# A change to a kernel

A Trainium2 kernel in raw Bass. Each change is traced through the code before it is run; then its result is given, and at the end why.

## The inputs

From the reference program:

~~~python
kernel_name = 'mk_conv_seq_d1_conv_nhwc256_r2_4ada1e'
~~~

The reference program's inputs, by name, type and shape:

~~~text
x: float32 [16, 32, 32, 128]
L0_conv_ln_gamma: float32 [128]
L0_conv_ln_beta: float32 [128]
L0_conv_mlp_w1: float32 [32, 4]
L0_conv_mlp_b1: float32 [32]
L0_conv_mlp_w2: float32 [4, 32]
L0_conv_mlp_b2: float32 [4]
L0_conv_in_w: float32 [256, 128]
L0_conv_in_b: float32 [256]
L0_conv_gru_wih_f: float32 [384, 256]
L0_conv_gru_whh_f: float32 [384, 128]
L0_conv_gru_bih_f: float32 [384]
L0_conv_gru_bhh_f: float32 [384]
L0_conv_gru_wih_b: float32 [384, 256]
L0_conv_gru_whh_b: float32 [384, 128]
L0_conv_gru_bih_b: float32 [384]
L0_conv_gru_bhh_b: float32 [384]
L0_conv_out_w: float32 [128, 256]
L0_conv_out_b: float32 [128]
~~~

## The kernel

This version passes the check below. Parts that the changes do not touch are left out, as marked.

~~~python
from contextlib import ExitStack
import concourse.bass as bass
from concourse import mybir
P = 128
B, H, WD, C = 16, 32, 32, 128
L = H * WD
DI = 2 * C
HID = 128
TB = 8
NBLK = L // TB
# ... lines 11 to 16 stand in the diff
I32 = mybir.dt.int32
ALU = mybir.AluOpType
# ... lines 19 to 26 stand in the diff
C_IND = C_ONES + P
C_END = C_IND + 2 * P
def shape_constants():
# ... lines 30 to 36 stand in the diff
    for i in range(H):
        src = min(max((i + 0.5) * (H + 2) / H - 0.5, 0.0), H + 1)
        lo = int(np.floor(src))
        w = src - lo
        for k, v in ((lo, 1.0 - w), (min(lo + 1, H + 1), w)):
            row = k - 1
            row = -row if row < 0 else (2 * (H - 1) - row if row > H - 1 else row)
            t[row, C_RESIZE + i] += v
        t[:, C_WLO + i] = 1.0 - w
        t[:, C_WHI + i] = w
        edge = 2.0 if i in (0, H - 1) else 3.0
        for k in range(4):
            t[i, C_POOLH + 4 * k + k] = edge / (9.0 * H * WD)
        t[:, C_POOLW + i] = edge
    t[:, C_ONES:C_ONES + P] = 1.0
    ind = t[:, C_IND:C_IND + 2 * P].reshape(P, TB, 2, B)
    for part in range(3):
        for d in range(2):
            ind[2 * part + d, :, d, :] = 1.0
    t[:, C_IND:C_IND + 2 * P] = ind.reshape(P, 2 * P)
    return t
def build(nc, x, gamma, beta, w1t, b1, w2t, b2, in_w, in_b, wiht, whht, bih, bhh, outwt, out_b, consts, out):
    ctx = ExitStack()
    def sb(name, shape, dt=F32):
        return ctx.enter_context(nc.sbuf_tensor(name, shape, dt))
    def sem(name):
        return ctx.enter_context(nc.semaphore(name))
    seq = sb("seq", [P, L, B])
# ... lines 65 to 82 stand in the diff
    whh = sb("whh", [P, 2, 3 * HID])
    wsplit = sb("wsplit", [P, 3, 2, 3 * HID], BF16)
    wcomb = sb("wcomb", [P, 2, 3 * HID])
    outw = sb("outw", [P, 2, C])
    brow = sb("brow", [1, 3, 2, 4 * HID])
    bsplit = sb("bsplit", [1, 3, 2 * 4 * HID + C], BF16)
    bias6 = sb("bias6", [6, 4 * HID], BF16)
    obrow = sb("obrow", [1, 2, C])
    obias = sb("obias", [3, C], BF16)
    ones3 = sb("ones3", [3, P], BF16)
    mlp1 = sb("mlp1", [4, 32])
# ... lines 94 to 101 stand in the diff
    scores = sb("scores", [4, B])
    hid1 = sb("hid1", [32, B])
    lg = sb("lg", [B, 16])
    diag = sb("diag", [B, B])
    mask = sb("mask", [P, B], I32)
    rev = sb("rev", [P, 2, TB, B])
    hist = sb("hist", [P, 2, 2, B, TB])
    state = sb("state", [P, RING, 3 * COLS])
    resid = sb("resid", [P, 2, COLS])
    low = sb("low", [P, 2, COLS], BF16)
    rpair = sb("rpair", [P, 2, 2 * COLS])
    ztrip = sb("ztrip", [P, 2, 3 * COLS])
    bank = [ctx.enter_context(nc.psum_tensor(f"bank{i}", [P, 512], F32)) for i in range(8)]
# ... lines 115 to 134 stand in the diff
    gray_mm = sem("gray_mm")
    gray_set = sem("gray_set")
    diff_mm = sem("diff_mm")
    gradh_set = sem("gradh_set")
    rows_mm = sem("rows_mm")
    gradv_set = sem("gradv_set")
    cols_set = sem("cols_set")
    pooled_set = sem("pooled_set")
# ... lines 143 to 151 left out
    select_done = sem("select_done")
# ... lines 153 to 157 left out
    update_ready = sem("update_ready")
    cand_pre = sem("cand_pre")
    cand_ready = sem("cand_ready")
    state_ready = sem("state_ready")
    resid_ready = sem("resid_ready")
    low_ready = sem("low_ready")
    neg_ready = sem("neg_ready")
# ... lines 165 to 195 stand in the diff
        def load_tiles(k, q, wait):
            if wait is not None:
                sp.wait_ge(y_used, wait)
            for kk in (k, k * -1 + (NBLK - 1)):
                sp.dma_start(tiles[:, bass.ds(kk, 1), :].rearrange("p a c -> p (a c)"),
# ... lines 201 to 206 stand in the diff
        with sp.Fori(NBLK // 4, NBLK // 2) as i:
            for q in range(2):
                for d in range(2):
                    k = i * 2 + q
                    kk = k if d == 0 else k * -1 + (NBLK - 1)
                    sp.wait_ge(y_used, i * 4 + (2 * q + d + 1))
# ... lines 213 to 242 stand in the diff
        g.memset(resid[:, :, :], 0.0).then_inc(init_done, 1)
        g.memset(low[:, :, :], 0.0).then_inc(init_done, 1)
# ... lines 245 to 251 stand in the diff
                            bsplit[0:1, k, d * 4 * HID:(d + 1) * 4 * HID]).then_inc(bias_rows, 16)
            g.dma_start(obias[k:k + 1, :], bsplit[0:1, k, 8 * HID:8 * HID + C]).then_inc(bias_rows, 16)
        def reorder(k, q, wait):
            g.wait_ge(state_ready, (k + 1) * TB)
            if wait:
                g.wait_ge(y_ready, k - 1)
            g.sem_inc(blocks_counted, 1)
            for d in range(2):
                h = state[:, q * TB:(q + 1) * TB, :].rearrange("p s (d b k) -> p s d b k", d=2, k=3)[:, :, d, :, 2]
                if d == 0:
                    ins = g.tensor_copy(hist[:, q, d], h.rearrange("p s b -> p b s"))
                else:
                    for s in range(TB):
                        ins = g.tensor_copy(hist[:, q, d, :, TB - 1 - s], h[:, s, :])
            ins.then_inc(hist_ready, 1)
        def reverse(k, q):
            for s in range(TB):
                ins = g.tensor_copy(rev[:, q, s, :], seq[:, bass.ds(k * -TB + (L - 1 - s), 1), :].rearrange("c a b -> c (a b)"))
            ins.then_inc(rev_ready, 1)
        g.wait_ge(select_done, 1)
        for q in range(2):
            reverse(q, q)
# ... lines 274 to 279 stand in the diff
                reverse(i * 2 + (q + 2), q)
        for q in range(2):
# ... lines 282 to 314 stand in the diff
        def body(base):
            for r in range(RING):
                q, s, e = r // TB, r % TB, r % 2
                turn = base + (r + 1)
                act.wait_ge(reset_pre, turn)
                act.activation(rpair[:, e, :].rearrange("p (d n k) -> p d n k", d=2, k=2)[:, :, :, 1],
                               R[q][:, s * COLS:(s + 1) * COLS].rearrange("p (d b) -> p d b", d=2), ACT.Sigmoid).then_inc(reset_ready, 1)
                act.wait_ge(update_pre, turn)
                act.activation(ztrip[:, e, :].rearrange("p (d n k) -> p d n k", d=2, k=3)[:, :, :, 2],
                               Z[q][:, s * COLS:(s + 1) * COLS].rearrange("p (d b) -> p d b", d=2), ACT.Sigmoid, scale=-1.0).then_inc(update_ready, 1)
                act.wait_ge(cand_pre, turn)
                act.activation(state[:, (r - 1) % RING, :].rearrange("p (n k) -> p n k", k=3)[:, :, 0],
                               cand[:, e * 2 * COLS:(e + 1) * 2 * COLS].rearrange("p (n k) -> p n k", k=2)[:, :, 1],
                               ACT.Tanh).then_inc(cand_ready, 1)
        body(0)
        with act.Fori(1, L // RING) as i:
            body(i * RING)
# ... lines 332 to 337 stand in the diff
                nc.tensor.matmul(bank[4 + d][:, 0:3 * HID], inw[:, k, :], wih[:, d, k, :],
                                 start=(k == 0), stop=(k == DI // P - 1))
            for k in range(DI // P):
# ... lines 341 to 367 stand in the diff
        pe.wait_ge(gradh_set, 1)
# ... lines 369 to 377 stand in the diff
        pe.wait_ge(hid_set, 1)
        nc.tensor.matmul(bank[5][0:B, 0:4], hid1[:, :], mlp2[:, :], start=True, stop=True).then_inc(logits_mm, 1)
        pe.wait_ge(diag_set, 1)
        nc.tensor.matmul(bank[4][:, 0:B], con[0:B, C_ONES:C_ONES + P], diag[:, :], start=True, stop=True).then_inc(mask_mm, 1)
        def mm(o, w, m, start=False):
            return nc.tensor.matmul(o, w, m, start=start, stop=True, skip_group_check=True)
        def nx(q):
            return NX[q][:, :].rearrange("p (s d b k) -> p s d b k", s=TB, d=2, k=2)
        def gate(banks, q):
            return banks[q][:, 0:TB * COLS].rearrange("p (s d b) -> p s d b", s=TB, d=2)
        def fill_bias(q, which):
            if which in (G_R, G_Z):
                bk = (R if which == G_R else Z)[q]
                return mm(bk[:, 0:2 * TB * B], bias6[:, which * HID:(which + 1) * HID],
                          ind[:, :], start=True)
            k = 0 if which == G_HN else 1
            return mm(NX[q][:, k::2], bias6[:, which * HID:(which + 1) * HID],
                      ind[:, :], start=(which == G_HN))
        def fill_input(q, kblk, g, d):
            src = seq[:, bass.ds(kblk * TB, TB), :] if d == 0 else rev[:, q]
            w = wcomb[:, d, g * HID:(g + 1) * HID]
            if g == G_N:
                return mm(nx(q)[:, :, d, :, 1], w, src)
            return mm(gate(R if g == G_R else Z, q)[:, :, d, :], w, src)
# ... lines 402 to 404 left out
        def fill(q, kblk, items, rev_turn=None):
            if rev_turn is not None:
# ... lines 407 to 412 left out
        def project(q, d):
            return mm(Y[:, d * C:(d + 1) * C], hist[:, q, d].rearrange("p b s -> p (b s)"), outw[:, d, :],
                      start=(d == 0))
        def project_forward(q):
            project(q, 0)
            return mm(Y[:, 0:C], ones3[:, :], obias[:, :])
        def step(base, r):
            q, s, e = r // TB, r % TB, r % 2
            prev = (r - 1) % RING
            h0 = state[:, prev, :].bitcast(BF16).rearrange("p (d b k) -> p d b k", d=2, k=6)[:, :, :, 5]
            h1 = resid[:, 1 - e, :].bitcast(BF16).rearrange("p (d b k) -> p d b k", d=2, k=2)[:, :, :, 1]
            h2 = low[:, 1 - e, :].rearrange("p (d b) -> p d b", d=2)
            def dst(g, d):
                if g == G_N:
                    return nx(q)[:, s, d, :, 0]
                return gate(R if g == G_R else Z, q)[:, s, d, :]
            def run(g, d, k, hp):
                return mm(dst(g, d), wsplit[:, k, d, g * HID:(g + 1) * HID], hp[:, d, :])
            step0 = isinstance(base, int) and base + r == 0
            if not step0:
                pe.wait_ge(state_ready, base + r)
            for g, ks in ((G_R, 3), (G_N, EARLY_N)):
                for d in range(2):
                    for k in range(ks):
                        run(g, d, k, h0)
            if not step0:
                pe.wait_ge(resid_ready, base + r)
            for d in range(2):
                for k in range(2):
                    run(G_R, d, k, h1)
            if not step0:
                pe.wait_ge(low_ready, base + r)
            for d in range(2):
                ins = run(G_R, d, 0, h2)
            ins.then_inc(reset_pre, 1)
            for d in range(2):
                for k in range(EARLY_N, 3):
                    run(G_N, d, k, h0)
                for k in range(2):
                    run(G_N, d, k, h1)
                ins = run(G_N, d, 0, h2)
            ins.then_inc(hn_ready, 1)
            for d in range(2):
                for k in range(3):
                    run(G_Z, d, k, h0)
                for k in (0, 1):
                    run(G_Z, d, k, h1)
                ins = run(G_Z, d, 0, h2)
            ins.then_inc(update_pre, 1)
        def body(base, kblk, first=False, last=False):
            for r in range(RING):
                q, s = r // TB, r % TB
                step(base, r)
                if not (last and q == 1):
                    fill(1 - q, kblk + (q + 1), FILL[s], kblk + (q + 2) if s == FIRST_BACKWARD else None)
                if s == TB - 1 and not (first and q == 0):
                    if not (first and q == 1):
                        pe.wait_ge(y_used, (kblk + (q - 1)) * 2)
                    pe.wait_ge(hist_ready, kblk + q)
                    project_forward(1 - q)
                if s == 0 and not (first and q == 0) and not (first and q == 1):
# ... lines 474 to 485 stand in the diff
        project(0, 1).then_inc(y_ready, 1)
        pe.wait_ge(y_used, 2 * (NBLK - 1))
        pe.wait_ge(hist_ready, NBLK)
        project_forward(1)
        project(1, 1).then_inc(y_ready, 1)
    @block.vector
    def _(dve):
        v = nc.vector
        links = [0]
        def link(ins):
            links[0] += 1
            ins.then_inc(link_v, 1)
# ... lines 498 to 569 stand in the diff
        link(v.tensor_tensor(gt[:, :, :], gray[:, 2:WD + 2, :], gray[:, 0:WD, :], ALU.subtract))
        absolute(gh[:, :, :], gt[:, :, :]).then_inc(gradh_set, 1)
        dve.wait_ge(gradh_set, 1)
        dve.wait_ge(diff_mm, 1)
        link(v.tensor_copy(gt[:, :, :].rearrange("h w b -> h (w b)"), bank[5][0:H, :]))
        link(absolute(gv[:, 1:WD + 1, :], gt[:, :, :]))
        link(v.tensor_copy(gv[:, 0, :], gv[:, 2, :]))
        link(v.tensor_copy(gv[:, WD + 1, :], gv[:, WD - 1, :]))
        half = WD // 2
        def weights(col, w0):
            return con[0:H, col + w0:col + w0 + half].unsqueeze(2).to_broadcast([H, half, B])
        for lo, w0 in ((0, 0), (half + 1, half)):
            dst = g4[:, 1, w0:w0 + half, :]
            link(v.tensor_tensor(gt[:, w0:w0 + half, :], gv[:, lo:lo + half, :], weights(C_WLO, w0), ALU.mult))
            link(v.tensor_tensor(dst, gv[:, lo + 1:lo + 1 + half, :], weights(C_WHI, w0), ALU.mult))
# ... lines 585 to 599 stand in the diff
        v.tensor_scalar(hid1[:, :], bank[4][0:32, 0:B], mlpb1[:, 0:1], 0.0, ALU.add, ALU.max).then_inc(hid_set, 1)
        dve.wait_ge(logits_mm, 1)
        link(v.tensor_tensor(lg[:, 0:4], bank[5][0:B, 0:4], mlpb2[:, :], ALU.add))
        link(v.tensor_reduce(lg[:, 13:14], lg[:, 0:4], AX, ALU.max))
        v.tensor_scalar(lg[:, 12:13], lg[:, 13:14], -1.0, None, ALU.mult).then_inc(logits_set, 1)
        dve.wait_ge(exp_set, 1)
        link(v.tensor_reduce(lg[:, 14:15], lg[:, 4:8], AX, ALU.add))
        link(v.reciprocal(lg[:, 15:16], lg[:, 14:15]))
        link(v.tensor_scalar(lg[:, 8:12], lg[:, 4:8], lg[:, 15:16], None, ALU.mult))
        link(v.tensor_scalar(lg[:, 4:5], lg[:, 8:9], lg[:, 9:10], None, ALU.is_lt))
        link(v.tensor_scalar(lg[:, 5:7], lg[:, 10:12], lg[:, 9:10], None, ALU.is_le))
        link(v.tensor_tensor(lg[:, 7:8], lg[:, 5:6], lg[:, 6:7], ALU.mult))
        link(v.tensor_tensor(lg[:, 7:8], lg[:, 7:8], lg[:, 4:5], ALU.mult))
        v.tensor_scalar(diag[:, :], con[0:B, C_IDENT:C_IDENT + B], lg[:, 7:8], None, ALU.mult).then_inc(diag_set, 1)
# ... lines 614 to 621 stand in the diff
            dve.wait_ge(tile_in[landed[0]], landed[1])
# ... lines 623 to 635 stand in the diff
                dve.wait_ge(neg_ready, base + r)
            v.tensor_tensor_scan(state[:, r, :], ztrip[:, e, :], state[:, prev, :], 0.0,
                                 ALU.mult, ALU.add).then_inc(state_ready, 1)
            new = state[:, r, :].rearrange("p (n k) -> p n k", k=3)
            hi = state[:, r, :].bitcast(BF16).rearrange("p (n k) -> p n k", k=6)[:, :, 5]
            dve.wait_ge(state_ready, turn)
            v.tensor_tensor(resid[:, e, :], new[:, :, 2], hi, ALU.subtract).then_inc(resid_ready, 1)
            dve.wait_ge(resid_ready, turn)
            v.tensor_tensor(low[:, e, :], resid[:, e, :],
# ... lines 645 to 654 stand in the diff
        with dve.Fori(1, NBLK // 4) as i:
            body(i * RING, i * 2, False, ((0, i * 32), (1, i * 32)))
        with dve.Fori(NBLK // 4, NBLK // 2) as i:
            body(i * RING, i * 2, False, ((0, 8 * NBLK), (1, 8 * NBLK)))
        for k in (NBLK - 2, NBLK - 1):
            for d in range(2):
                add_output(k, d, k + 1, (k % 2, 8 * NBLK))
    ctx.close()
def kernel(x, L0_conv_ln_gamma, L0_conv_ln_beta, L0_conv_mlp_w1, L0_conv_mlp_b1, L0_conv_mlp_w2, L0_conv_mlp_b2,
# ... lines 664 to 674 left out
    arrays = {
        "x": x, "gamma": column(L0_conv_ln_gamma), "beta": column(L0_conv_ln_beta),
        "w1t": turned(L0_conv_mlp_w1), "b1": column(L0_conv_mlp_b1), "w2t": turned(L0_conv_mlp_w2), "b2": np.asarray(L0_conv_mlp_b2)[None, :],
        "in_w": L0_conv_in_w, "in_b": turned(np.asarray(L0_conv_in_b).reshape(DI // P, P)),
        "wiht": turned(both(L0_conv_gru_wih_f, L0_conv_gru_wih_b)),
        "whht": turned(both(L0_conv_gru_whh_f, L0_conv_gru_whh_b)),
        "bih": both(L0_conv_gru_bih_f, L0_conv_gru_bih_b)[:, None, :],
        "bhh": both(L0_conv_gru_bhh_f, L0_conv_gru_bhh_b)[:, None, :],
        "outwt": turned(L0_conv_out_w), "out_b": np.asarray(L0_conv_out_b)[None, :], "consts": shape_constants(),
# ... lines 684 to 686 left out
    for name, a in arrays.items():
        a = np.ascontiguousarray(a)
        fed[f"in_{name}"] = a
        aps.append(nc.dram_tensor(f"in_{name}", a.shape, mybir.dt.from_np(a.dtype), kind="ExternalInput").ap())
    aps.append(nc.dram_tensor("out", (B, H, WD, C), F32, kind="ExternalOutput").ap())
# ... lines 692 to 694 left out
~~~

## The check

Each version is built for the chip and then run in the instruction-level simulator with its race detector on. The run must end, and the outputs must be finite and agree with the reference within bounds. A version can fail by a data race, a semaphore race, a deadlock, NaN or inf, wrong values, a read of memory that it has not written, or a refusal by the build. The simulator fills memory that was never written with NaN and refuses most reads of bytes that still belong to an earlier tile.

## Change 1, to the kernel above

~~~diff
--- before.py
+++ after.py
@@ -11,6 +11,9 @@
 RING = 2 * TB
 COLS = 2 * B
 TPP = L // P
+EDGE = 4 * TB
+SLOTS = 4
+JA = 2
 EPS = 1e-5
 F32 = mybir.dt.float32
 BF16 = mybir.dt.bfloat16
@@ -19,8 +22,13 @@
 ACT = mybir.ActivationFunctionType
 AX = mybir.AxisListType.X
 G_R, G_Z, G_N, G_HN = range(4)
-C_IDENT, C_SLIDE, C_DIFF, C_RESIZE, C_POOLH = 0, 128, 191, 223, 255
-C_WLO = 271
+C_IDENT = 0
+C_SELECT = C_IDENT + P
+C_MEAN = C_SELECT + P
+C_DIFF = C_MEAN + H
+C_RESIZE = C_DIFF + H
+C_POOLH = C_RESIZE + H
+C_WLO = C_POOLH + 16
 C_WHI = C_WLO + WD
 C_POOLW = C_WHI + WD
 C_ONES = C_POOLW + WD
@@ -30,7 +38,10 @@
     import numpy as np
     t = np.zeros((P, C_END), np.float32)
     t[:, C_IDENT:C_IDENT + P] = np.eye(P)
-    t[:, C_SLIDE + H - 1] = 1.0 / C
+    ppr = P // H
+    for p in range(P):
+        t[p, C_SELECT + (p % ppr) * H + p // ppr] = 1.0 / C
+    t[:, C_MEAN:C_MEAN + H] = 1.0 / C
     for i in range(1, H - 1):
         t[i + 1, C_DIFF + i] += 1.0
         t[i - 1, C_DIFF + i] -= 1.0
@@ -65,18 +76,20 @@
     big = sb("big", [P, L * B])
     seq_v = big[:, :].rearrange("c (t b) -> c t b", b=B)
     tiles = big[:, :].rearrange("p (k c) -> p k c", c=C)
-    xin = sb("xin", [P, 2, TPP, C])
-    xhat = sb("xhat", [P, 2, TPP, C])
-    stats = sb("stats", [P, 2, TPP, 6])
-    moments = sb("moments", [P, 2, TPP, 2])
-    std = sb("std", [P, 2, TPP])
-    rstd = sb("rstd", [P, 2, TPP])
-    shift = sb("shift", [P, 2, TPP])
+    xin = sb("xin", [P, SLOTS, TPP, C])
+    stats = sb("stats", [P, SLOTS, TPP, 6])
+    moments = sb("moments", [P, SLOTS, TPP, 2])
+    std = sb("std", [P, SLOTS, TPP])
+    rstd = sb("rstd", [P, SLOTS, TPP])
+    shift = sb("shift", [P, SLOTS, TPP])
+    gamma_row = sb("gamma_row", [P, C])
+    weighted = sb("weighted", [P, C])
+    gray_tok = sb("gray_tok", [P, B, TPP])
+    beta_mean = sb("beta_mean", [H, 1])
     gb = sb("gb", [P, 2])
     eps = sb("eps", [P, 1])
     con = sb("con", [P, C_END])
     ind = sb("ind", [6, 2 * P], BF16)
-    ones_bf = sb("ones_bf", [1, P], BF16)
     inw = sb("inw", [P, DI // P, C])
     inb = sb("inb", [P, DI // P])
     wih = sb("wih", [P, 2, DI // P, 3 * HID])
@@ -94,8 +107,8 @@
     mlpb1 = sb("mlpb1", [32, 1])
     mlp2 = sb("mlp2", [32, 4])
     mlpb2 = sb("mlpb2", [B, 4])
-    g4 = xin[0:H].rearrange("h q j c -> h (q j c)").rearrange("h (k w b) -> h k w b", k=4, b=B)
-    spare = xhat[0:H].rearrange("h q j c -> h (q j c)").rearrange("h (w b) -> h w b", b=B)
+    g4 = xin[0:H, 0:2].rearrange("h q j c -> h (q j c)").rearrange("h (k w b) -> h k w b", k=4, b=B)
+    spare = xin[0:H, 2:4].rearrange("h q j c -> h (q j c)").rearrange("h (w b) -> h w b", b=B)
     gray, gv, gh = spare[:, 0:WD + 2], spare[:, WD + 2:2 * WD + 4], spare[:, 2 * WD + 4:3 * WD + 4]
     gt = sb("gt", [H, WD, B])
     pooled = sb("pooled", [H, 4, B])
@@ -115,20 +128,24 @@
     R, Z, NX, Y = bank[0:2], bank[2:4], bank[4:6], bank[6]
     cand = bank[7]
     w_in = sem("w_in")
-    x_in0 = sem("x_in0")
-    x_in1 = sem("x_in1")
+    first_in = sem("first_in")
+    x_in = [sem(f"x_in{q}") for q in range(SLOTS)]
     stats_set = sem("stats_set")
     moments_set = sem("moments_set")
     std_set = sem("std_set")
     rstd_set = sem("rstd_set")
     shift_set = sem("shift_set")
-    xhat_set = sem("xhat_set")
+    xhat_act = sem("xhat_act")
+    xhat_pool = sem("xhat_pool")
+    gray_sum = sem("gray_sum")
+    beta_mm = sem("beta_mm")
+    select_rest = sem("select_rest")
+    fold_set = sem("fold_set")
+    link_g = sem("link_g")
     xT_set = sem("xT_set")
     seq_set = sem("seq_set")
-    seqv_set = sem("seqv_set")
     w_mm = sem("w_mm")
     link_v = sem("link_v")
-    bias_set = sem("bias_set")
     bias_rows = sem("bias_rows")
     cast_set = sem("cast_set")
     weights_set = sem("weights_set")
@@ -165,31 +182,61 @@
     hist_ready = sem("hist_ready")
     rev_ready = sem("rev_ready")
     images_counted = sem("images_counted")
+    tokens_counted = sem("tokens_counted")
     blocks_counted = sem("blocks_counted")
     y_ready = sem("y_ready")
     y_used = sem("y_used")
     tile_in0 = sem("tile_in0")
     tile_in1 = sem("tile_in1")
     out_done = sem("out_done")
-    x_in = (x_in0, x_in1)
     tile_in = (tile_in0, tile_in1)
     x_tok = x.rearrange("b h w c -> b (h w) c")
     out_tok = out.rearrange("b h w c -> b (h w) c")
     x_part = x_tok.rearrange("b (p j) c -> b p (j c)", j=TPP)
+    N_PARAM = 17
+    N_FIRST = 4
+    EARLY_N = 3
+    def ahead(rnd, q, o):
+        return rnd + (q + o) // SLOTS, (q + o) % SLOTS, rnd * SLOTS + (q + o + 1)
     block = ctx.enter_context(nc.Block())
     @block.sync
     def _(sp):
-        def load_image(b, q, wait):
-            if wait is not None:
-                sp.wait_ge(xhat_set, wait)
+        def load_image(rnd, q, wait):
+            b = rnd * SLOTS + q
+            if wait:
+                sp.wait_ge(gray_sum, b + (1 - SLOTS))
+                sp.wait_ge(xT_set, b * 2 + (2 - 2 * SLOTS))
             sp.dma_start(xin[:, q].rearrange("p j c -> p (j c)"),
                          x_part[bass.ds(b, 1)].rearrange("a p n -> (a p) n") if not isinstance(b, int) else x_part[b]
                          ).then_inc(x_in[q], 16)
-        load_image(0, 0, None)
-        load_image(1, 1, None)
-        with sp.Fori(1, B // 2) as i:
-            for q in range(2):
-                load_image(i * 2 + q, q, i * 2 + (q - 1))
+        load_image(0, 0, False)
+        load_image(0, 1, False)
+        for dst, src in ((con[:, :], consts), (gb[:, 0:1], gamma), (gb[:, 1:2], beta),
+                         (gamma_row[:, :], gamma.rearrange("c a -> a c").to_broadcast((P, C)))):
+            sp.dma_start(dst, src).then_inc(first_in, 16)
+        load_image(0, 2, False)
+        load_image(0, 3, False)
+        params = (
+            (inw[:, :, :], in_w.rearrange("(k p) c -> p k c", p=P)),
+            (inb[:, :], in_b),
+            (wih[:, 0], wiht[0].rearrange("(k p) m -> p k m", p=P)),
+            (wih[:, 1], wiht[1].rearrange("(k p) m -> p k m", p=P)),
+            (whh[:, 0], whht[0]), (whh[:, 1], whht[1]),
+            (outw[:, 0], outwt[0:HID]), (outw[:, 1], outwt[HID:2 * HID]),
+            (mlp1[:, :], w1t), (mlpb1[:, :], b1), (mlp2[:, :], w2t),
+            (mlpb2[:, :], b2.to_broadcast((B, 4))),
+            (brow[0:1, 1, 0, 0:3 * HID], bih[0]), (brow[0:1, 1, 1, 0:3 * HID], bih[1]),
+            (brow[0:1, 2, 0, 0:3 * HID], bhh[0]), (brow[0:1, 2, 1, 0:3 * HID], bhh[1]),
+            (obrow[0:1, 0, :], out_b),
+        )
+        assert len(params) == N_PARAM
+        for q in range(SLOTS):
+            load_image(1, q, True)
+            for dst, src in params[q * 5:q * 5 + 5]:
+                sp.dma_start(dst, src).then_inc(w_in, 16)
+        with sp.Fori(2, B // SLOTS) as i:
+            for q in range(SLOTS):
+                load_image(i, q, True)
         sp.wait_ge(select_done, 1)
         def tile_rows(t, k):
             return t[:, bass.ds(k * TB, TB), :]
@@ -201,6 +248,7 @@
                              tile_rows(x_tok, kk)).then_inc(tile_in[q], 16)
         load_tiles(0, 0, None)
         load_tiles(1, 1, None)
+        sp.wait_ge(select_rest, 1)
         with sp.Fori(1, NBLK // 4) as i:
             for q in range(2):
                 load_tiles(i * 2 + q, q, i * 4 + (2 * q - 2))
@@ -213,30 +261,9 @@
                     sp.dma_start(tile_rows(out_tok, kk),
                                  tiles[:, bass.ds(kk, 1), :].rearrange("p a c -> p (a c)")).then_inc(out_done, 16)
         sp.wait_ge(out_done, 16 * NBLK)
-    N_PARAM = 20
-    EARLY_N = 3
     N_INIT = 7
     @block.gpsimd
     def _(g):
-        n = 0
-        for dst, src in (
-            (con[:, :], consts), (gb[:, 0:1], gamma),
-            (gb[:, 1:2], beta),
-            (inw[:, :, :], in_w.rearrange("(k p) c -> p k c", p=P)),
-            (inb[:, :], in_b),
-            (wih[:, 0], wiht[0].rearrange("(k p) m -> p k m", p=P)),
-            (wih[:, 1], wiht[1].rearrange("(k p) m -> p k m", p=P)),
-            (whh[:, 0], whht[0]), (whh[:, 1], whht[1]),
-            (outw[:, 0], outwt[0:HID]), (outw[:, 1], outwt[HID:2 * HID]),
-            (mlp1[:, :], w1t), (mlpb1[:, :], b1), (mlp2[:, :], w2t),
-            (mlpb2[:, :], b2.to_broadcast((B, 4))),
-            (brow[0:1, 1, 0, 0:3 * HID], bih[0]), (brow[0:1, 1, 1, 0:3 * HID], bih[1]),
-            (brow[0:1, 2, 0, 0:3 * HID], bhh[0]), (brow[0:1, 2, 1, 0:3 * HID], bhh[1]),
-            (obrow[0:1, 0, :], out_b),
-        ):
-            g.dma_start(dst, src).then_inc(w_in, 16)
-            n += 1
-        assert n == N_PARAM
         g.memset(rpair[:, :, :], 0.0).then_inc(init_done, 1)
         g.memset(ztrip[:, :, :], 0.0).then_inc(init_done, 1)
         g.memset(state[:, :, :], 0.0).then_inc(init_done, 1)
@@ -245,7 +272,46 @@
         g.wait_ge(init_done, 5)
         for q in range(2):
             g.memset(ztrip[:, q, :].rearrange("p (n e) -> p n e", e=3)[:, :, 1], 1.0).then_inc(init_done, 1)
-        g.wait_ge(bias_set, 1)
+        def normalise(rnd, q):
+            turn = ahead(rnd, q, 0)[2]
+            g.wait_ge(shift_set, turn)
+            for j in range(JA, TPP):
+                ins = g.tensor_scalar(xin[:, q, j, :], xin[:, q, j, :], rstd[:, q, j:j + 1], shift[:, q, j:j + 1],
+                                      ALU.mult, ALU.add)
+            ins.then_inc(xhat_pool, 1)
+        g.wait_ge(first_in, 16 * N_FIRST)
+        for q in range(SLOTS):
+            normalise(0, q)
+        with g.Fori(1, B // SLOTS) as i:
+            for q in range(SLOTS):
+                normalise(i, q)
+        links = [0]
+        def link(ins):
+            links[0] += 1
+            ins.then_inc(link_g, 1)
+            g.wait_ge(link_g, links[0])
+        g.wait_ge(w_in, 16 * N_PARAM)
+        w_all = whh[:, :, :].rearrange("p d n -> p (d n)")
+        parts = [wsplit[:, k].rearrange("p d n -> p (d n)") for k in range(3)]
+        link(g.tensor_copy(parts[0], w_all))
+        link(g.tensor_tensor(w_all, w_all, parts[0], ALU.subtract))
+        link(g.tensor_copy(parts[1], w_all))
+        link(g.tensor_tensor(w_all, w_all, parts[1], ALU.subtract))
+        g.tensor_copy(parts[2], w_all).then_inc(weights_set, 1)
+        g.wait_ge(fold_set, 2)
+        for d in range(2):
+            link(g.tensor_tensor(brow[0:1, 0, d, 0:3 * HID], brow[0:1, 0, d, 0:3 * HID],
+                                 brow[0:1, 1, d, 0:3 * HID], ALU.add))
+            link(g.tensor_tensor(brow[0:1, 0, d, 0:2 * HID], brow[0:1, 0, d, 0:2 * HID],
+                                 brow[0:1, 2, d, 0:2 * HID], ALU.add))
+            link(g.tensor_copy(brow[0:1, 0, d, 3 * HID:4 * HID], brow[0:1, 2, d, 2 * HID:3 * HID]))
+        for src, at in ((brow[0:1, 0, :, :].rearrange("a d n -> a (d n)"), 0), (obrow[0:1, 0, :], 8 * HID)):
+            n = src.shape[-1]
+            for k in range(3):
+                link(g.tensor_copy(bsplit[0:1, k, at:at + n], src))
+                if k < 2:
+                    link(g.tensor_tensor(src, src, bsplit[0:1, k, at:at + n], ALU.subtract))
+        g.tensor_copy(ind[:, :], con[0:6, C_IND:C_IND + 2 * P]).then_inc(cast_set, 1)
         for k in range(3):
             for d in range(2):
                 g.dma_start(bias6[2 * k + d:2 * k + d + 1, :],
@@ -274,6 +340,7 @@
         for q in range(2):
             reorder(q, q, False)
             reverse(q + 2, q)
+        g.wait_ge(select_rest, 1)
         with g.Fori(1, NBLK // 2 - 1) as i:
             for q in range(2):
                 reorder(i * 2 + q, q, True)
@@ -282,33 +349,51 @@
             reorder(NBLK - 2 + q, q, True)
     @block.scalar
     def _(act):
-        def normalise(q, turn, first):
+        def deviation(rnd, q, o):
+            _, qo, turn = ahead(rnd, q, o)
             act.wait_ge(moments_set, turn)
-            act.activation(std[:, q, :], moments[:, q, :, 1], ACT.Sqrt, bias=eps[:, 0:1]).then_inc(std_set, 1)
-            act.wait_ge(shift_set, turn)
-            if not first:
-                act.wait_ge(xT_set, turn * 2 - 4)
-            for j in range(TPP):
-                ins = act.activation(xhat[:, q, j, :], xin[:, q, j, :], ACT.Identity,
+            act.activation(std[:, qo, :], moments[:, qo, :, 1], ACT.Sqrt, bias=eps[:, 0:1]).then_inc(std_set, 1)
+        def normalise(rnd, q):
+            act.wait_ge(shift_set, ahead(rnd, q, 0)[2])
+            for j in range(JA):
+                ins = act.activation(xin[:, q, j, :], xin[:, q, j, :], ACT.Identity,
                                      bias=shift[:, q, j:j + 1], scale=rstd[:, q, j:j + 1])
-            ins.then_inc(xhat_set, 1)
-        def evacuate(b, q, turn):
+            ins.then_inc(xhat_act, 1)
+        def evacuate(rnd, q):
+            _, q1, turn = ahead(rnd, q, -1)
             for half in range(2):
                 act.wait_ge(xT_set, turn * 2 + (half - 1))
-                dst = seq[:, :, :].rearrange("c (p j) b -> c j p b", j=TPP)[:, 4 * half:4 * half + 4, :, bass.ds(b, 1)]
-                act.activation(dst.rearrange("c j p b -> c j (p b)"),
-                               bank[2 * q + half][:, :].rearrange("c (j p) -> c j p", j=4), ACT.Identity,
-                               bias=gb[:, 1:2], scale=gb[:, 0:1]).then_inc(seq_set, 1)
+                src = bank[2 * (q1 % 2) + half]
+                dst = seq[:, :, :].rearrange("c (p j) b -> c j p b", j=TPP)[:, 4 * half:4 * half + 4, :, bass.ds(turn - 1, 1)]
+                act.activation(dst.rearrange("c j p b -> c j (p b)"), src[:, :].rearrange("c (j p) -> c j p", j=4),
+                               ACT.Identity, bias=gb[:, 1:2], scale=gb[:, 0:1])
+                dst = seq_v.rearrange("c (m j h) b -> c j h m b", m=WD // TPP, j=TPP)[
+                    :, 4 * half:4 * half + 4, :, :, bass.ds(turn - 1, 1)].rearrange("c j h m b -> c j h (m b)")
+                act.activation(dst, src[:, :].rearrange("c (j h m) -> c j h m", j=4, m=WD // TPP),
+                               ACT.Identity, bias=gb[:, 1:2], scale=gb[:, 0:1]).then_inc(seq_set, 1)
+        def image(rnd, q, first=False, last=False):
+            normalise(rnd, q)
+            if not (first and q == 0):
+                evacuate(rnd, q)
+            if not (last and q >= SLOTS - 2):
+                deviation(rnd, q, 2)
         act.wait_ge(cast_set, 1)
-        normalise(0, 1, True)
-        normalise(1, 2, True)
-        act.wait_ge(w_in, 16 * N_PARAM)
-        evacuate(0, 0, 1)
-        with act.Fori(1, B // 2) as i:
-            for q in range(2):
-                normalise(q, i * 2 + (q + 1), False)
-                evacuate(i * 2 + (q - 1), 1 - q, i * 2 + q)
-        evacuate(B - 1, 1, B)
+        deviation(0, 0, 0)
+        deviation(0, 0, 1)
+        act.wait_ge(first_in, 16 * N_FIRST)
+        for q in range(SLOTS):
+            image(0, q, first=True)
+        with act.Fori(1, B // SLOTS - 1) as i:
+            for q in range(SLOTS):
+                image(i, q)
+        for q in range(SLOTS):
+            image(B // SLOTS - 1, q, last=True)
+        evacuate(B // SLOTS, 0)
+        act.wait_ge(w_mm, 1)
+        for d in range(2):
+            act.copy(wcomb[:, d, :], bank[4 + d][:, 0:3 * HID])
+        for d in range(2):
+            act.copy(brow[0:1, 0, d, 0:3 * HID], bank[6 + d][0:1, 0:3 * HID]).then_inc(fold_set, 1)
         act.wait_ge(logits_set, 1)
         act.activation(lg[:, 4:8], lg[:, 0:4], ACT.Exp, bias=lg[:, 12:13]).then_inc(exp_set, 1)
         act.wait_ge(init_done, N_INIT)
@@ -332,6 +417,24 @@
     @block.tensor
     def _(pe):
         identity = con[:, C_IDENT:C_IDENT + P]
+        def transposes(rnd, q, first=False):
+            turn = ahead(rnd, q, 0)[2]
+            for half in range(2):
+                pe.wait_ge(xhat_act, turn)
+                if half == 1:
+                    pe.wait_ge(xhat_pool, turn)
+                if not (first and q < 2):
+                    pe.wait_ge(seq_set, turn * 2 + (half - 5))
+                for j in range(4):
+                    ins = nc.tensor.transpose(bank[2 * (q % 2) + half][:, j * P:(j + 1) * P],
+                                              xin[:, q, 4 * half + j, :], identity)
+                ins.then_inc(xT_set, 1)
+        pe.wait_ge(first_in, 16 * N_FIRST)
+        for q in range(SLOTS):
+            transposes(0, q, True)
+        with pe.Fori(1, B // SLOTS) as i:
+            for q in range(SLOTS):
+                transposes(i, q)
         pe.wait_ge(w_in, 16 * N_PARAM)
         for d in range(2):
             for k in range(DI // P):
@@ -341,27 +444,12 @@
                 ins = nc.tensor.matmul(bank[6 + d][0:1, 0:3 * HID], inb[:, k:k + 1], wih[:, d, k, :],
                                        start=(k == 0), stop=(k == DI // P - 1))
         ins.then_inc(w_mm, 1)
-        def transposes(q, turn, first):
-            pe.wait_ge(xhat_set, turn)
-            for half in range(2):
-                if not first:
-                    pe.wait_ge(seqv_set, turn * 2 + (half - 5))
-                for j in range(4):
-                    ins = nc.tensor.transpose(bank[2 * q + half][:, j * P:(j + 1) * P],
-                                              xhat[:, q, 4 * half + j, :], identity)
-                ins.then_inc(xT_set, 1)
-        transposes(0, 1, True)
-        transposes(1, 2, True)
-        with pe.Fori(1, B // 2) as i:
-            for q in range(2):
-                transposes(q, i * 2 + (q + 1), False)
-        pe.wait_ge(seq_set, 2 * B)
-        pe.wait_ge(weights_set, 2)
-        for h in range(H):
-            ins = nc.tensor.matmul(bank[4][0:H, :], con[:, C_SLIDE + H - 1 - h:C_SLIDE + 2 * H - 1 - h],
-                                   seq[:, h * WD:(h + 1) * WD, :].rearrange("c t b -> c (t b)"),
-                                   start=(h == 0), stop=(h == H - 1))
-        ins.then_inc(gray_mm, 1)
+        pe.wait_ge(fold_set, 2)
+        pe.wait_ge(gray_sum, B)
+        for k in range(P // H):
+            nc.tensor.matmul(bank[4][0:H, k * P:(k + 1) * P], con[:, C_SELECT + k * H:C_SELECT + (k + 1) * H],
+                             gray_tok[:, :, :].rearrange("p b j -> p (b j)"), start=True, stop=True)
+        nc.tensor.matmul(bank[5][0:H, 0:1], con[:, C_MEAN:C_MEAN + H], gb[:, 1:2], start=True, stop=True).then_inc(gray_mm, 1)
         pe.wait_ge(gray_set, 1)
         nc.tensor.matmul(bank[5][0:H, :], con[0:H, C_DIFF:C_DIFF + H],
                          gray[:, 1:WD + 1, :].rearrange("h w b -> h (w b)"), start=True, stop=True).then_inc(diff_mm, 1)
@@ -369,9 +457,9 @@
         nc.tensor.matmul(bank[4][0:H, :], con[0:H, C_RESIZE:C_RESIZE + H],
                          gh[:, :, :].rearrange("h w b -> h (w b)"), start=True, stop=True).then_inc(rows_mm, 1)
         pe.wait_ge(pooled_set, 1)
-        for k in range(4):
+        for k, at in enumerate((0, 1, 3, 2)):
             ins = nc.tensor.matmul(bank[5][0:4, 0:B], con[0:H, C_POOLH + 4 * k:C_POOLH + 4 * k + 4],
-                                   pooled[:, k, :], start=(k == 0), stop=(k == 3))
+                                   pooled[:, at, :], start=(k == 0), stop=(k == 3))
         ins.then_inc(scores_mm, 1)
         pe.wait_ge(scores_set, 1)
         nc.tensor.matmul(bank[4][0:32, 0:B], mlp1[:, :], scores[:, :], start=True, stop=True).then_inc(hid_mm, 1)
@@ -474,12 +562,13 @@
                     project(q, 1).then_inc(y_ready, 1)
         pe.wait_ge(bias_rows, 16 * 9)
         pe.wait_ge(cast_set, 2)
-        pe.wait_ge(weights_set, 2)
+        pe.wait_ge(weights_set, 1)
         pe.wait_ge(select_done, 1)
         pe.wait_ge(init_done, N_INIT)
         for items in FILL:
             fill(0, 0, items, 1)
         body(0, 0, first=True)
+        pe.wait_ge(select_rest, 1)
         with pe.Fori(1, L // RING - 1) as i:
             body(i * RING, i * 2)
         body(L - RING, NBLK - 2, last=True)
@@ -498,72 +587,60 @@
             dve.wait_ge(link_v, links[0])
         link(v.memset(ones3[:, :], 1.0))
         v.memset(eps[:, :], EPS).then_inc(cast_set, 1)
-        def statistics(q, turn, landed, first):
-            dve.wait_ge(x_in[q], landed)
-            if not first:
-                dve.wait_ge(std_set, turn - 2)
-                dve.wait_ge(xhat_set, turn - 2)
+        def statistics(rnd, q, o):
+            r1, q1, turn = ahead(rnd, q, o)
+            dve.wait_ge(x_in[q1], r1 * 16 + 16)
             for j in range(TPP):
-                ins = v.bn_stats(out=stats[:, q, j, :], in_=xin[:, q, j, :])
+                ins = v.bn_stats(out=stats[:, q1, j, :], in_=xin[:, q1, j, :])
             ins.then_inc(stats_set, 1)
             dve.wait_ge(stats_set, turn)
             dve.sem_inc(images_counted, 1)
             for j in range(TPP):
-                ins = v.bn_aggr(out=moments[:, q, j, :], in_=stats[:, q, j, :])
+                ins = v.bn_aggr(out=moments[:, q1, j, :], in_=stats[:, q1, j, :])
             ins.then_inc(moments_set, 1)
+        def scales(rnd, q, o):
+            _, q1, turn = ahead(rnd, q, o)
             dve.wait_ge(std_set, turn)
-            v.reciprocal(rstd[:, q, :], std[:, q, :]).then_inc(rstd_set, 1)
+            v.reciprocal(rstd[:, q1, :], std[:, q1, :]).then_inc(rstd_set, 1)
             dve.wait_ge(rstd_set, turn)
             dve.wait_ge(moments_set, turn)
-            v.scalar_tensor_tensor(out=shift[:, q, :], in0=moments[:, q, :, 0], scalar=-1.0, in1=rstd[:, q, :],
+            v.scalar_tensor_tensor(out=shift[:, q1, :], in0=moments[:, q1, :, 0], scalar=-1.0, in1=rstd[:, q1, :],
                                    op0=ALU.mult, op1=ALU.mult).then_inc(shift_set, 1)
-        def evacuate_columns(b, q, turn):
-            hp = WD // TPP
-            for half in range(2):
-                dve.wait_ge(seq_set, turn * 2 + (half - 1))
-                dst = seq_v.rearrange("c (m j h) b -> c j h m b", m=hp, j=TPP)[
-                    :, 4 * half:4 * half + 4, :, :, bass.ds(b, 1)].rearrange("c j h m b -> c j h (m b)")
-                v.tensor_scalar(dst, bank[2 * q + half][:, :].rearrange("c (j h m) -> c j h m", j=4, m=hp),
-                                gb[:, 0:1], gb[:, 1:2], ALU.mult, ALU.add).then_inc(seqv_set, 1)
-        statistics(0, 1, 16, True)
-        statistics(1, 2, 16, True)
-        dve.wait_ge(w_in, 16 * N_PARAM)
-        evacuate_columns(0, 0, 1)
-        with dve.Fori(1, B // 2) as i:
-            for q in range(2):
-                statistics(q, i * 2 + (q + 1), i * 16 + 16, False)
-                evacuate_columns(i * 2 + (q - 1), 1 - q, i * 2 + q)
-        evacuate_columns(B - 1, 1, B)
-        w_all = whh[:, :, :].rearrange("p d n -> p (d n)")
-        parts = [wsplit[:, k].rearrange("p d n -> p (d n)") for k in range(3)]
-        link(v.tensor_copy(parts[0], w_all))
-        link(v.tensor_tensor(w_all, w_all, parts[0], ALU.subtract))
-        link(v.tensor_copy(parts[1], w_all))
-        link(v.tensor_tensor(w_all, w_all, parts[1], ALU.subtract))
-        v.tensor_copy(parts[2], w_all).then_inc(weights_set, 1)
-        dve.wait_ge(w_mm, 1)
-        for d in range(2):
-            ins = v.tensor_copy(wcomb[:, d, :], bank[4 + d][:, 0:3 * HID])
-        ins.then_inc(weights_set, 1)
-        for d in range(2):
-            link(v.tensor_tensor(brow[0:1, 0, d, 0:3 * HID], bank[6 + d][0:1, 0:3 * HID],
-                                 brow[0:1, 1, d, 0:3 * HID], ALU.add))
-            link(v.tensor_tensor(brow[0:1, 0, d, 0:2 * HID], brow[0:1, 0, d, 0:2 * HID],
-                                 brow[0:1, 2, d, 0:2 * HID], ALU.add))
-            link(v.tensor_copy(brow[0:1, 0, d, 3 * HID:4 * HID], brow[0:1, 2, d, 2 * HID:3 * HID]))
-        for src, at in ((brow[0:1, 0, :, :].rearrange("a d n -> a (d n)"), 0), (obrow[0:1, 0, :], 8 * HID)):
-            n = src.shape[-1]
-            for k in range(3):
-                link(v.tensor_copy(bsplit[0:1, k, at:at + n], src))
-                if k < 2:
-                    link(v.tensor_tensor(src, src, bsplit[0:1, k, at:at + n], ALU.subtract))
-        v.tensor_copy(ind[:, :], con[0:6, C_IND:C_IND + 2 * P]).then_inc(bias_set, 1)
-        dve.wait_ge(bias_set, 1)
-        v.tensor_copy(ones_bf[:, :], con[0:1, C_ONES:C_ONES + P]).then_inc(cast_set, 1)
+        def gray_sums(rnd, q):
+            _, q1, turn = ahead(rnd, q, -1)
+            dve.wait_ge(xhat_act, turn)
+            dve.wait_ge(xhat_pool, turn)
+            for j in range(TPP):
+                ins = v.scalar_tensor_tensor(out=weighted[:, :], in0=xin[:, q1, j, :], scalar=1.0, in1=gamma_row[:, :],
+                                             op0=ALU.mult, op1=ALU.mult,
+                                             accum_out=gray_tok[:, bass.ds(turn - 1, 1), j:j + 1].rearrange("p a b -> p (a b)"))
+            ins.then_inc(gray_sum, 1)
+        def image(rnd, q, first=False, last=False):
+            if not (last and q >= SLOTS - 2):
+                statistics(rnd, q, 2)
+            if not (first and q == 0):
+                gray_sums(rnd, q)
+            if not (last and q == SLOTS - 1):
+                scales(rnd, q, 1)
+        statistics(0, 0, 0)
+        statistics(0, 0, 1)
+        scales(0, 0, 0)
+        dve.wait_ge(first_in, 16 * N_FIRST)
+        for q in range(SLOTS):
+            image(0, q, first=True)
+        with dve.Fori(1, B // SLOTS - 1) as i:
+            for q in range(SLOTS):
+                image(i, q)
+        for q in range(SLOTS):
+            image(B // SLOTS - 1, q, last=True)
+        gray_sums(B // SLOTS, 0)
         def absolute(dst, src):
             return v.scalar_tensor_tensor(out=dst, in0=src, scalar=-1.0, in1=src, op0=ALU.mult, op1=ALU.max)
         dve.wait_ge(gray_mm, 1)
-        link(v.tensor_copy(gray[:, 1:WD + 1, :].rearrange("h w b -> h (w b)"), bank[4][0:H, :]))
+        link(v.tensor_copy(beta_mean[:, :], bank[5][0:H, 0:1]))
+        link(v.tensor_scalar(gray[:, 1:WD + 1, :].rearrange("h (k j) b -> h k b j", j=TPP),
+                             bank[4][0:H, :].rearrange("h (k b j) -> h k b j", b=B, j=TPP),
+                             beta_mean[:, 0:1], None, ALU.add))
         v.tensor_copy(gray[:, 0, :], gray[:, 2, :])
         v.tensor_copy(gray[:, WD + 1, :], gray[:, WD - 1, :]).then_inc(gray_set, 1)
         dve.wait_ge(gray_set, 1)
@@ -585,15 +662,15 @@
             link(v.tensor_tensor(dst, dst, gt[:, w0:w0 + half, :], ALU.add))
         dve.wait_ge(rows_mm, 1)
         link(v.tensor_copy(g4[:, 0].rearrange("h w b -> h (w b)"), bank[4][0:H, :]))
-        link(v.tensor_tensor(g4[:, 2], g4[:, 0], g4[:, 1], ALU.add))
-        link(v.tensor_scalar(g4[:, 2], g4[:, 2], 0.5, None, ALU.mult))
-        link(v.tensor_tensor(g4[:, 3], g4[:, 0], g4[:, 1], ALU.subtract))
-        link(absolute(g4[:, 3], g4[:, 3]))
+        link(v.tensor_tensor(g4[:, 2], g4[:, 0], g4[:, 1], ALU.subtract))
+        link(absolute(g4[:, 2], g4[:, 2]))
         poolw = con[0:H, C_POOLW:C_POOLW + WD].unsqueeze(2).to_broadcast([H, WD, B])
-        for k in range(4):
+        for k in range(3):
             ins = v.tensor_tensor(g4[:, k], g4[:, k], poolw, ALU.mult)
         link(ins)
-        v.tensor_reduce(pooled[:, :, :], g4[:, :, :, :].rearrange("h k w b -> h k b w"), AX, ALU.add).then_inc(pooled_set, 1)
+        link(v.tensor_reduce(pooled[:, 0:3, :], g4[:, 0:3, :, :].rearrange("h k w b -> h k b w"), AX, ALU.add))
+        link(v.tensor_tensor(pooled[:, 3, :], pooled[:, 0, :], pooled[:, 1, :], ALU.add))
+        v.tensor_scalar(pooled[:, 3, :], pooled[:, 3, :], 0.5, None, ALU.mult).then_inc(pooled_set, 1)
         dve.wait_ge(scores_mm, 1)
         v.tensor_copy(scores[:, :], bank[5][0:4, 0:B]).then_inc(scores_set, 1)
         dve.wait_ge(hid_mm, 1)
@@ -614,8 +691,11 @@
         dve.wait_ge(mask_mm, 1)
         link(v.tensor_copy(mask[:, :], bank[4][:, 0:B]))
         dve.wait_ge(seq_set, 2 * B)
-        dve.wait_ge(seqv_set, 2 * B)
-        v.copy_predicated(seq[:, :, :], mask[:, :].unsqueeze(1).to_broadcast([P, L, B]), seq_v).then_inc(select_done, 1)
+        def select(t0, t1):
+            return v.copy_predicated(seq[:, t0:t1, :], mask[:, :].unsqueeze(1).to_broadcast([P, t1 - t0, B]),
+                                     seq_v[:, t0:t1, :])
+        select(0, EDGE)
+        select(L - EDGE, L).then_inc(select_done, 1)
         dve.wait_ge(init_done, N_INIT)
         def add_output(j, d, ready, landed):
             dve.wait_ge(y_ready, ready)
@@ -623,13 +703,17 @@
             kk = j if d == 0 else j * -1 + (NBLK - 1)
             t = tiles[:, bass.ds(kk, 1), :].rearrange("p a c -> p (a c)")
             v.tensor_tensor(t, Y[:, d * C:(d + 1) * C], t, ALU.add).then_inc(y_used, 1)
-        def step(base, r):
+        def step(base, r, selecting):
             q, s, e, prev = r // TB, r % TB, r % 2, (r - 1) % RING
             turn = base + (r + 1)
+            share = (L - 2 * EDGE) // RING
+            at = EDGE + r * share
             dve.wait_ge(reset_ready, turn)
             dve.wait_ge(hn_ready, turn)
             v.tensor_tensor_scan(cand[:, e * 2 * COLS:(e + 1) * 2 * COLS], rpair[:, e, :], NX[q][:, s * 2 * COLS:(s + 1) * 2 * COLS], 0.0,
                                  ALU.mult, ALU.add).then_inc(cand_pre, 1)
+            if selecting:
+                select(at, at + share * 2 // 5)
             dve.wait_ge(cand_ready, turn)
             dve.wait_ge(update_ready, turn)
             if not (isinstance(base, int) and base + r == 0):
@@ -645,10 +729,14 @@
                             resid[:, e, :].bitcast(BF16).rearrange("p (n k) -> p n k", k=2)[:, :, 1],
                             ALU.subtract).then_inc(low_ready, 1)
             v.tensor_scalar(new[:, :, 1], new[:, :, 2], -1.0, None, ALU.mult).then_inc(neg_ready, 1)
+            if selecting:
+                ins = select(at + share * 2 // 5, at + share)
+                if r == RING - 1:
+                    ins.then_inc(select_rest, 1)
         def body(base, kblk, first, landed):
             for r in range(RING):
                 q, s = r // TB, r % TB
-                step(base, r)
+                step(base, r, first)
                 if s in (3, 5) and not first:
                     add_output(kblk + (q - 2), s // 4, kblk + (q - 1), landed[q])
         body(0, 0, True, None)
~~~

### Trace

1. The diff in order.
- Constants: `EDGE`=32, `SLOTS`=4, `JA`=2; `con` columns become identity, `C_SELECT` (4×32), `C_MEAN` (32), then the rest.
- SBUF: `xin` has 4 slots normalised in place, `xhat` goes; `gamma_row`, `weighted`, `gray_tok`, `beta_mean` are new; `spare` moves to `xin` slots 2 and 3.
- Semaphores: `first_in`, `x_in[0..3]`, `xhat_act`, `xhat_pool`, `gray_sum`, `select_rest`, `fold_set`, `link_g` are new; `xhat_set`, `seqv_set`, `bias_set` go.
- SP: parameter loads and image loads with new waits.
- Pool: normalises `j` in 2..7, splits weights and biases.
- ACT: normalises `j` in 0..1, evacuates both layouts, copies folded weights.
- PE: transposes moved first; the gray matmuls use `gray_tok` and banks 4, 5.
- DVE: pipelined statistics, gray sums, split selection, three-plane pooling.

2. Space. Old `xin` plus `xhat` was 2·2·8·512 = 16384 bytes per partition; new `xin` is 4·8·512 = 16384. `gamma_row`, `weighted` and `gray_tok` add 512 bytes each, and `con` grows by under 400 bytes. Growth is about 2 KiB, with `ones_bf` removed.

3. SP loads. Does a reload overwrite a live slot? For b=4, slot 0, the waits are `gray_sum` ≥ 1 and `xT_set` ≥ 2, the DVE and PE readers of image 0. For b=15 they are 12 and 24, image 11. Parameters are slices of 5, 5, 5, 2, which is 17 = `N_PARAM`; `first_in` receives 4·16 = 64. The counts agree.

4. Does the pipeline stall? DVE issues statistics for turns 1 and 2, then `scales` turn 1 (needs `std_set` 1). ACT supplies std 1 and 2 before its first `image`. DVE `image(0,0)` does statistics 3 and scales 2; ACT `image(0,0)` normalises turn 1 and gives std 3. DVE `image(0,1)` does statistics 4, gray sums 1, scales 3. DVE `image(0,2)` needs `x_in[0]` ≥ 32, which needs gray sum 1 and both transposes of turn 1; those precede it. A middle trip i=1, q=0 takes statistics 7, gray 4, scales 6. In the last trip statistics end at turn 16 (q=1), scales at turn 16 (q=2), and `gray_sums(4, 0)` takes turn 16. No cycle appears.

5. Reuse of small buffers. `scales` turn 5 rewrites `rstd` and `shift` slot 0. DVE has already passed `gray_sums` turn 1, whose `xhat_act` and `xhat_pool` waits cover both readers. `std` slot 0 is rewritten by ACT after `moments_set` 5, after the turn-1 reciprocal, whose `rstd_set` DVE awaited.

6. Transposes: who writes each chunk read by PE? ACT runs `for j in range(JA)`, so j = 0, 1, then increments `xhat_act`. Pool runs `for j in range(JA, TPP)`, so j = 2, 3, 4, 5, 6, 7, then increments `xhat_pool`. PE reads `xin[:, q, 4 * half + j, :]` with j in 0..3: half 0 reads chunks 0, 1, 2, 3 and half 1 reads 4..7.

7. PE waits for `xhat_act` in both halves, but for the Pool only under `if half == 1`. In turn 1, half 0, the waits are `first_in` ≥ 64 and `xhat_act` ≥ 1; `not (first and q < 2)` is false, so no `seq_set` wait exists. Chunks 2 and 3 of slot 0 are then read. Pool writes these after `shift_set` ≥ 1, the same signal that releases ACT. Does ACT wait for Pool anywhere before `xhat_act` 1? Its waits are `cast_set` 1, `moments_set` 1 and 2, `first_in`, `shift_set` 1. The first three name DVE and SP, the last DVE. Nothing orders Pool's writes of chunks 2 and 3 before the PE read.

8. Could a later turn be closed indirectly? For turn 3, half 0, PE waits `seq_set` ≥ 1, an evacuation of turn 1. That proves Pool's turn 1 only. PE's own half 1 of turn 2 waited for `xhat_pool` ≥ 2, still one short. At turn 16 half 0, the last known Pool count is 15. The gap therefore exists for all 16 images. The engines are independent processors joined only by semaphores, as the Trainium skill's architecture page states, so this is an unordered SBUF write and read. Timing worsens it: ACT has two chunks to finish, Pool six.

9. PSUM reuse in the same code. Turn 3 half 0 targets bank 0 and waits `seq_set` ≥ 1, attached to the second ACT read of bank 0; ACT is strict FIFO. Half 1 waits 2. Banks 4 to 7 carry the fold; PE waits `fold_set` ≥ 2 before the gray matmuls rewrite banks 4 and 5, after ACT's ordered copies.

10. `weighted` is written eight times in a row by DVE without a wait; it is never read, and that engine's queue is strict FIFO. `gray_tok` columns are distinct, and PE waits `gray_sum` ≥ 16.

11. Selection. Edge tokens 0..31 and 992..1023 are blocks 0..3 and 124..127. SP's early tiles use blocks 0, 1, 126, 127; `reverse(2)` and `reverse(3)` use 125 and 124; PE's first body reads up to block 2. The share is (1024−64)/16 = 60, split 24 and 36, ending at 992. Wider uses wait for `select_rest` ≥ 1.

12. Pooling. Plane 2 is now the difference and `pooled` 3 the average; the order `(0, 1, 3, 2)` restores the old filters. `cast_set` is raised by DVE, then by Pool only after `fold_set`, which ACT raises after its own wait for 1, so no count is ambiguous.

13. Weighing: deadlock, space and semaphore counts hold. The fault is certain in structure and met at the first image: PE half 0 reads chunks 2 and 3 while Pool may still be writing them in place. The race detector should report an unordered write and read on `xin` before any output comparison. Wrong values would be the consequence if values alone were examined.

Verdict before the run: it fails with a data race (chance of passing: 3 in 100).

### Result

The version failed with a data race.

~~~text
RaceCondition: Single-core race (core 0)
READ(xin) without proper synchronization with prior op WRITE(xin) which is Pool instruction #13, but this READ is only synchronized with Pool instructions through #4.
Prior Instruction I-335 :  PL TensorScalarPtr wait:S[shift_set]>=1 out=[dt.float32@xin_set+256:[[4096, 128], [1, 128]]] in=[dt.float32@xin_set+256:[[4096, 128], [1, 128]], dt.float32@rstd_set+2:[[32, 128], [1, 1]], dt.float32@shift_set+2:[[32, 128], [1, 1]]] op0=AluOpType.mult reverse0=False op1=AluOpType.add reverse1=False apply_transpose=False is_tensor_scalar_addr=False is_scalar_tensor_tensor=False is_tensor_tensor_scan=False negate_second_output=False 
Current Instruction I-1227 :  PE Matmult out=[dt.float32@bank0_set+256:[[512, 128], [1, 128]]] in=[dt.float32@con_set:[[848, 128], [1, 128]], dt.float32@xin_set+256:[[4096, 128], [1, 128]]] start_tensor_calc=True stop_tensor_calc=True is_transpose=True tile_size=(128, 128) tile_position=(0, 0) 
~~~

## Trying a fix

Step 7 found this fault. The Matmult reads `xin` at offset 256, which is 2·128, chunk 2 of slot 0; Pool's TensorScalarPtr, #13, writes it, but PE's ordering reaches only #4. Half 0 needs `xhat_pool` too; waiting there keeps the `JA` split.

~~~diff
--- before.py
+++ after.py
@@ -422,6 +422,5 @@
             for half in range(2):
                 pe.wait_ge(xhat_act, turn)
-                if half == 1:
-                    pe.wait_ge(xhat_pool, turn)
+                pe.wait_ge(xhat_pool, turn)
                 if not (first and q < 2):
                     pe.wait_ge(seq_set, turn * 2 + (half - 5))
~~~

PE now waits for both writers of image `turn` before either half, so chunks 2 and 3 are finished before they are read. Pool's normalise waits only on `first_in` and `shift_set`, neither of which needs PE's same turn, so no cycle arises. No count or space changes. What remains is a second fault the first one hid, perhaps the repeated writes to `weighted` or the split selection; the traced waits there look sound, which makes a pass likely. Chance of passing: 87 in 100.

The patched version failed with a data race.

~~~text
RaceCondition: Single-core race (core 0)
WRITE(weighted) without proper synchronization with prior op WRITE(weighted) which is DVE instruction #71, but this WRITE is only synchronized with DVE instructions through #62.
Prior Instruction I-3544 : DVE TensorScalarPtr wait:S[xhat_pool]>=1 out=[dt.float32@weighted_set:[[128, 128], [1, 128]], dt.float32@gray_tok_set:[[128, 128], [1, 1]]] in=[dt.float32@xin_set:[[4096, 128], [1, 128]], 1, dt.float32@gamma_row_set:[[128, 128], [1, 128]]] op0=AluOpType.mult reverse0=False op1=AluOpType.mult reverse1=False apply_transpose=False is_tensor_scalar_addr=False is_scalar_tensor_tensor=True is_tensor_tensor_scan=False negate_second_output=False 
[cut]
~~~

### A second try, on top of the first

The first fault is gone; another that it hid now shows. Two DVE writes of `weighted` are unordered: prior #71 is chunk 0 of turn 1, while the later write is synchronized only through #62. The code counts 2 memsets, four 16-instruction `statistics` and two 2-instruction `scales`, 70 in all; #62 is the last `bn_stats` of turn 4, reached by the `stats_set` wait. `gray_sums`, added by the change, then writes one `weighted` eight times without waiting. The message's end is cut. Step 10's strict FIFO does not order completion. A repair that keeps the one buffer has to order the eight writes and also turns 15 and 16, which have no `scales` between them. Eight buffers would cost space and miss the latter; the unused `tokens_counted` plus a `gray_sum` wait cover both.

~~~diff
--- before.py
+++ after.py
@@ -614,5 +614,9 @@
                                              op0=ALU.mult, op1=ALU.mult,
                                              accum_out=gray_tok[:, bass.ds(turn - 1, 1), j:j + 1].rearrange("p a b -> p (a b)"))
+                if j < TPP - 1:
+                    ins.then_inc(tokens_counted, 1)
+                    dve.wait_ge(tokens_counted, turn * (TPP - 1) + (j + 2 - TPP))
             ins.then_inc(gray_sum, 1)
+            dve.wait_ge(gray_sum, turn)
         def image(rnd, q, first=False, last=False):
             if not (last and q >= SLOTS - 2):
~~~

Each turn raises `tokens_counted` seven times: turn 1 waits for 1 to 7, turn 16 for 106 to 112. The eighth write raises `gray_sum`, and DVE waits for that turn's count, so every next write of `weighted` is ordered. Each wait names an increment DVE has already issued, so no cycle arises, and no memory is added. The risks are a dynamic wait expression inside `Fori` and another race later in the change; similar expressions already stand there. Chance of passing: 80 in 100.

The patched version passed the check.

The run confirms the two patches together; the first alone failed, the second was not run alone, and the patched version was not run on a chip. They cure both reported races and keep the `JA` split. PE half 0 gives up its overlap with Pool's chunks 4 to 7, and DVE any overlap among the eight writes. "The traced waits there look sound" was false for `weighted`: step 10 traced none. "Does not order completion" goes beyond the message, which shows only that the check wants a wait.

## Why change 1 failed

The rule for the first fault is from the Trainium skill's architecture page: engines share no order except through semaphores. Before the change ACT normalised all eight chunks and raised `xhat_set` after the last, so PE's one wait covered both halves.

The second fault has its own rule. The check also wants two writes of the same SBUF bytes by DVE ordered by a wait or an explicit drain. The Trainium skill's VectorE page likewise says that a start-to-start gap is not a data-visibility fence. `gray_sums` writes all of `weighted` for every chunk. A count on each write, waited for before the next one, supplies that order. The code before the change had no such scratch output.

A chip could be harmed by the first fault: PE could transpose raw or partly normalised chunks 2 and 3, which feed `seq` and `seq_v`. For the second, `weighted` is never read and the `gray_tok` columns are distinct, so no printed line would carry a wrong value from it. The second patch orders those writes as the check asks and changes no value that the printed code uses.

The trace in hindsight. The forecast of a data race was right, and steps 6 and 7 decided it.

Step 8 has one false statement: "That proves Pool's turn 1 only." `seq_set` ≥ 1 comes from ACT's half 0 evacuation, which waits for `xT_set` ≥ 1, a half 0 transpose with no Pool wait; it proves no Pool normalisation. What PE knows of Pool at turn 3, a count of 2, comes from its own half 1 of turn 2, so the gap stands.

Step 10 was wrong to pass the repeated writes of `weighted` on queue order. The first try's run reported two of these writes once the race on `xin` was gone, and the patched version adds waits there. Step 13 therefore counted one fault where the change held two. That the buffer is never read makes its contents harmless, but does not make its writes ordered.

To carry over. When a buffer's production is split between two engines, list which chunks each writes and compare that split with each consumer's own split. Every consumer part that touches another engine's chunks must be ordered after that engine's completion, by its own wait or by a chain of waits through other engines. A scratch output that nobody reads still counts: DVE writes of the same SBUF bytes need a wait or an explicit drain between them for this check.
